# A change to a kernel

A Trainium2 kernel in raw Bass. Each change is traced through the code before it is run; then its result is given, and at the end why.

## The inputs

From the reference program:

~~~python
kernel_name = 'mk_hybrid_d2_jaxref_r8_0e72be'
~~~

The reference program's inputs, by name, type and shape:

~~~text
L0_attn_a_query: float32 [2, 1024, 256]
L0_attn_a_w_q: float32 [256, 2048]
L0_attn_a_b_q: float32 [2048]
L0_attn_a_w_k: float32 [256, 2048]
L0_attn_a_b_k: float32 [2048]
L0_attn_a_w_v: float32 [256, 2048]
L0_attn_a_b_v: float32 [2048]
L0_attn_a_w_o: float32 [2048, 256]
L0_attn_a_b_o: float32 [256]
L0_attn_b_Wk: float32 [256, 256]
L0_attn_b_Wv: float32 [256, 256]
L0_attn_b_Wo: float32 [256, 256]
L0_attn_b_ln_gamma: float32 [256]
L0_attn_b_ln_beta: float32 [256]
L0_ffn_w_gate_up: float32 [2048, 256]
L0_ffn_w_proj: float32 [256, 1024]
L1_attn_a_Wq: float32 [256, 256]
L1_attn_a_Wk: float32 [64, 256]
L1_attn_a_Wv: float32 [64, 256]
L1_attn_a_Wo: float32 [256, 256]
L1_attn_b_Wq: float32 [2048, 256]
L1_attn_b_Wk: float32 [2048, 256]
L1_attn_b_Wv: float32 [2048, 256]
L1_attn_b_Wo: float32 [256, 2048]
L1_ffn_SU_ug: float32 [256]
L1_ffn_SU_dp: float32 [1024]
L1_ffn_Wscale_ug: float32 [2048]
L1_ffn_Wscale_dp: float32 [256]
L1_ffn_W_up: float32 [1024, 256]
L1_ffn_W_gate: float32 [1024, 256]
L1_ffn_W_down: float32 [256, 1024]
~~~

## The kernel

This version passes the check below. Parts that the changes do not touch are left out, as marked.

~~~python
from contextlib import ExitStack
import concourse.bass as bass
from concourse import mybir
F32 = mybir.dt.float32
F32R = mybir.dt.float32r
BF16 = mybir.dt.bfloat16
ALU = mybir.AluOpType
ACT = mybir.ActivationFunctionType
AX = mybir.AxisListType
P = 128
BATCH, SEQ, D = 2, 1024, 256
TOK = BATCH * SEQ
NT = TOK // P
QT = SEQ // P
DC = D // P
LN_EPS = 1e-5
FLT_EPS = 2.0 ** -23
FF = 1024
FC = FF // P
HEADS = 16
DH = 128
BIG = 1e30
RAW = 12 * DH + 2 * D + 6
class Scope:
# ... lines 25 to 31 left out
    def sb(self, name, shape, dt=F32):
        return self.ctx.enter_context(self.nc.sbuf_tensor(f"{self.name}_{name}", shape, dt))
    def ps(self, name, shape, dt=F32):
        return self.ctx.enter_context(self.nc.psum_tensor(f"{self.name}_{name}", shape, dt))
    def sem(self, name):
        self.sems.append(self.nc.alloc_semaphore(f"{self.name}_{name}"))
        return self.sems[-1]
    def clear(self):
        for sem in self.sems:
# ... lines 41 to 45 left out
def layer_norm(nc, name, src, dst, consts, gamma_beta=None):
    split = isinstance(dst, list)
    with Scope(nc, name) as s:
        GT = 4
        NG = NT // GT
# ... lines 51 to 59 left out
        block = s.block()
# ... lines 61 to 88 left out
        def _(act):
            act.wait_ge(mv_done, NT)
            nc.scalar.activation(std[:, :], mv[:, :, 1], ACT.Sqrt, bias=consts["eps"][:, 0:1]).then_inc(std_done, 1)
            for g in range(NG):
                act.wait_ge(turn_done, g + 1)
                for c in range(DC):
# ... lines 95 to 97 left out
                    else:
                        op = nc.scalar.activation(out, turned[g % 2][c][:, :], ACT.Identity,
                                                  scale=gamma_beta[:, c:c + 1],
# ... lines 101 to 103 left out
        def _(pe):
            for g in range(NG):
                if g >= 2:
                    pe.wait_ge(low_done if split else copy_done, (g - 1) * DC)
                pe.wait_ge(xn_done, g * GT + GT)
                for c in range(DC):
                    for j in range(GT):
                        mm = nc.tensor.transpose(turned[g % 2][c][:, j * P:(j + 1) * P],
                                                 xn[g % 2][:, j, c * P:(c + 1) * P], consts["ident"][:, :])
                mm.then_inc(turn_done, 1)
def causal_attention(nc, name, X, consts, pack, cap_dram, slopes=None, out_bias=None, ternary=None):
# ... lines 115 to 122 left out
    with Scope(nc, name) as s:
        raw = s.sb("raw", [P, RAW])
        wqk = [[s.sb(f"wqk{e}{p}", [P, 4 * DH], F32R) for p in "hl"] for e in range(2)]
        wv = [s.sb(f"wv{p}", [P, DC, 2 * DH], F32R) for p in "hl"]
        wo = [[s.sb(f"wo{i}{p}", [P, 2, D], F32R) for p in "hl"] for i in range(2)]
        bqk = [s.sb(f"bqk{i}", [P, 4]) for i in range(2)]
        XT = [s.sb(f"XT{p}", [P, DC, SEQ], F32R) for p in "hl"]
        q = [[s.sb(f"q{i}{p}", [P, SEQ], F32R) for p in "hl"] for i in range(2)]
        k = [[s.sb(f"k{i}{p}", [P, SEQ], F32R) for p in "hl"] for i in range(2)]
        V = [[s.sb(f"V{i}{p}", [P, QT, 2 * DH], F32R) for p in "hl"] for i in range(2)]
# ... lines 133 to 158 left out
        S = [s.ps(f"S{i}", [P, SEQ]) for i in range(2)]
# ... lines 160 to 168 left out
        block = s.block()
        def others(U):
# ... lines 171 to 191 left out
            kind, g = ("pv", "o")[u % 2], (u - 4) // 2 % 4
            at = n if u >= 4 else n - 1
# ... lines 194 to 201 left out
        for U in range(-1, LAST):
# ... lines 203 to 224 left out
        def at(U):
# ... lines 226 to 339 left out
        def _(pe):
            def product(out, lhs, rhs, start=True, stop=True):
                nc.tensor.matmul(out, lhs[H], rhs[H], start=start, stop=False)
                nc.tensor.matmul(out, lhs[H], rhs[L], start=False, stop=False)
                return nc.tensor.matmul(out, lhs[L], rhs[H], start=False, stop=stop)
# ... lines 345 to 357 left out
            def turn(x):
                _, U, a = x
                u = U % QT
                if a == 0:
                    pe.wait_ge(exp_done, U + 1)
                for kt in range(4 * a, min(4 * a + 4, u + 1)):
                    mm = nc.tensor.transpose(bank(x)[:, (kt % 4) * P:(kt % 4 + 1) * P],
                                             prob[u % 4][:, kt * P:(kt + 1) * P], consts["ident"][:, :])
                return mm
            def use(x):
                kind, n, i = x
# ... lines 369 to 432 left out
        def _(act):
# ... lines 434 to 444 left out
            def high(x):
                kind, n, i = x
# ... lines 447 to 467 left out
            def scaled_out(x):
# ... lines 469 to 476 left out
                nc.scalar.activation(part[(i - 1) % 2][:, 1, :], bank(x)[:, D:2 * D], ACT.Copy,
                                     scale=rinv[:, c + 1:c + 2]).then_inc(o_out, 1)
            def exp(U):
# ... lines 480 to 483 left out
                nc.scalar.activation(prob[u % 4][:, 0:end], src[:, 0:end], ACT.Exp, bias=nmin[:, at(U):at(U) + 1],
                                     scale=-1.0, accum_out=rsum[:, at(U):at(U) + 1]).then_inc(exp_done, 1)
# ... lines 486 to 521 left out
        def _(dve):
# ... lines 523 to 532 left out
            def low(x):
                kind, n, i = x
# ... lines 535 to 585 left out
            def smallest(U):
# ... lines 587 to 589 left out
                if alibi:
# ... lines 591 to 595 left out
                    src, add = prob[u % 4][:, 0:end], slope[n % 2][:, 0:end]
                else:
                    src, add = S[u % 2][:, 0:end], cap[:, SEQ - end:SEQ]
# ... lines 599 to 634 left out
def ffn(nc, name, X, consts, w1, w2, rms, weights_in=None, convert=None):
    H, L = 0, 1
    GT = 4
    NG = NT // GT
    N = GT * P
    with Scope(nc, name) as s:
# ... lines 641 to 645 left out
        XT = [[s.sb(f"XT{i}{p}", [P, DC, N], F32R) for p in "hl"] for i in range(2)]
# ... lines 647 to 669 left out
        block = s.block()
        @block.tensor
        def _(pe):
            def product(out, terms, start, stop):
                for x, (lhs, rhs) in enumerate(terms):
                    mm = nc.tensor.matmul(out, lhs, rhs, start=start and x == 0, stop=stop and x == len(terms) - 1)
                return mm
# ... lines 677 to 691 left out
            def project(g, s):
                t, half = divmod(s, 2)
# ... lines 694 to 706 left out
            def turn(g, c):
                pe.wait_ge(xn_done, GT * (g + 1))
                if g:
                    pe.wait_ge(xl_done, DC * (g - 1) + c + 1)
                    if rms and g >= 2 and c == 0:
                        pe.wait_ge(msq_done, g - 1)
                for j in range(GT):
                    mm = nc.tensor.transpose(xp[c][:, j * P:(j + 1) * P], xn[:, j, c * P:(c + 1) * P],
                                             consts["ident"][:, :])
                mm.then_inc(xt_done, 1)
# ... lines 717 to 812 left out
        def _(dve):
# ... lines 814 to 867 left out
            for g in range(NG + 1):
                for f in range(FC):
# ... lines 870 to 885 left out
                    add = scaled_add if rms else plain_add
# ... lines 887 to 891 left out
def hadamard_weights(nc, name, consts, io, w1, w2):
    with Scope(nc, name) as s:
        NCOL = 512
# ... lines 895 to 903 left out
        w_in, dn_in, fold, mixed, done = (s.sem(x) for x in ("w_in", "dn_in", "fold", "mixed", "done"))
        block = s.block()
# ... lines 906 to 908 left out
        def _(sp):
            sp.dma_start(wdn[0][:, :, :], io["dn1"]).then_inc(dn_in, 16)
            sp.dma_start(wug[:, :, :], io["ug1"]).then_inc(w_in, 16)
            sp.dma_start(had[:, :, :], io["had"]).then_inc(w_in, 16)
            sp.dma_start(sc1[:, :], io["sc1"]).then_inc(w_in, 16)
            sp.dma_start(sc2[:, :], io["sc2"]).then_inc(w_in, 16)
            sp.dma_start(su[:, :], io["su"]).then_inc(w_in, 16)
        @block.tensor
        def _(pe):
            pe.wait_ge(w_in, 80)
            for k in range(n1 + n2):
                if k >= 2:
                    pe.wait_ge(done, k - 1)
                if k < n1:
                    ci, n = divmod(k, 2 * FF // NCOL)
# ... lines 924 to 934 left out
        def fold_chunks(pool):
            pool.wait_ge(dn_in, 16)
            for i, h in enumerate((1, 2, 4)):
# ... lines 938 to 941 left out
                nc.gpsimd.tensor_tensor(b[:, :, 0, :], a[:, :, 0, :], a[:, :, 1, :], ALU.add).then_inc(fold, 1)
                nc.gpsimd.tensor_tensor(b[:, :, 1, :], a[:, :, 0, :], a[:, :, 1, :], ALU.subtract).then_inc(fold, 1)
        @block.vector
        def _(dve):
            dve.wait_ge(w_in, 80)
            for k in range(n1 + n2):
# ... lines 948 to 951 left out
                if k < n1:
                    ci, n = divmod(k, 2 * FF // NCOL)
                    nc.vector.scalar_tensor_tensor(out[:, :], acc[k % 2][:, :], su[:, ci:ci + 1],
                                                   sc1[:, n * NCOL:(n + 1) * NCOL],
                                                   ALU.mult, ALU.mult).then_inc(done, 1)
                else:
                    c = 2 * (k - n1)
                    nc.vector.scalar_tensor_tensor(out[:, 0:D], acc[k % 2][:, 0:D], su[:, DC + c:DC + c + 1],
                                                   sc2[:, :], ALU.mult, ALU.mult).then_inc(half_done, 1)
                    nc.vector.scalar_tensor_tensor(out[:, D:2 * D], acc[k % 2][:, D:2 * D],
                                                   su[:, DC + c + 1:DC + c + 2], sc2[:, :],
                                                   ALU.mult, ALU.mult).then_inc(done, 1)
        def place(parts1, parts2, k):
            if k < n1:
                ci, n = divmod(k, 2 * FF // NCOL)
# ... lines 967 to 970 left out
        def _(act):
            for k in range(n1 + n2):
                act.wait_ge(done, k + 1)
                nc.scalar.activation(place(w1[0], w2[0], k), full[k % 2][:, :], ACT.Copy).then_inc(high_done, 1)
        @block.gpsimd
        def _(pool):
            fold_chunks(pool)
            for k in range(n1 + n2):
                pool.wait_ge(high_done, k + 1)
                nc.gpsimd.tensor_tensor(place(w1[1], w2[1], k), full[k % 2][:, :],
                                        place(w1[0], w2[0], k).bitcast(F32), ALU.subtract).then_inc(low_done, 1)
def rotary_features(nc, name, XT, jobs, table):
    with Scope(nc, name) as s:
        N = 512
# ... lines 985 to 992 left out
        w_in, pe_done, mul_done, add_done = (s.sem(x) for x in ("w_in", "pe", "mul", "add"))
        block = s.block()
        work = [(k, m, n) for k, job in enumerate(jobs) for m in range(job[3]) for n in range(TOK // N)]
        @block.sync
        def _(sp):
            sp.dma_start(cs[:, :, :], table).then_inc(w_in, 16)
            for k, job in enumerate(jobs):
                sp.dma_start(w_sb[k][:, :, :, :], job[1]).then_inc(w_in, 16)
        @block.tensor
        def _(pe):
            pe.wait_ge(w_in, 16 * (1 + len(jobs)))
            for i, (k, m, n) in enumerate(work):
                M = jobs[k][2]
                if i >= 2:
                    pe.wait_ge(mul_done, 2 * (i - 1))
                for v, bank in enumerate((pa, pb)):
                    for c in range(DC):
                        mm = nc.tensor.matmul(bank[i % 2][0:M, :], w_sb[k][:, v, c, m * M:(m + 1) * M],
                                              XT[:, c, n * N:(n + 1) * N], start=(c == 0), stop=(c == DC - 1))
                mm.then_inc(pe_done, 1)
        @block.vector
        def _(dve):
            dve.wait_ge(w_in, 16 * (1 + len(jobs)))
            for i, (k, m, n) in enumerate(work):
                M, pos = jobs[k][2], n * N % SEQ
                dve.wait_ge(pe_done, i + 1)
                if i >= 2:
                    dve.wait_ge(add_done, i - 1)
                nc.vector.tensor_tensor(ta[i % 2][0:M, :], pa[i % 2][0:M, :], cs[0:M, 0, pos:pos + N],
                                        ALU.mult).then_inc(mul_done, 1)
                nc.vector.tensor_tensor(tb[i % 2][0:M, :], pb[i % 2][0:M, :], cs[0:M, 1, pos:pos + N],
                                        ALU.mult).then_inc(mul_done, 1)
        @block.gpsimd
        def _(pool):
            for i, (k, m, n) in enumerate(work):
                dst, M = jobs[k][0], jobs[k][2]
                pool.wait_ge(mul_done, 2 * (i + 1))
                nc.gpsimd.tensor_tensor(dst[0:M, m, n * N:(n + 1) * N], ta[i % 2][0:M, :], tb[i % 2][0:M, :],
                                        ALU.add).then_inc(add_done, 1)
def project_tokens(nc, name, XT, w_dram, width, put):
    with Scope(nc, name) as s:
        w = s.sb("w", [P, DC, width])
        acc = [s.ps(f"acc{i}", [P, width]) for i in range(4)]
        w_in, pe_done, out_done = s.sem("w_in"), s.sem("pe"), s.sem("out")
        block = s.block()
        @block.sync
        def _(sp):
            sp.dma_start(w[:, :, :], w_dram).then_inc(w_in, 16)
        @block.tensor
        def _(pe):
            pe.wait_ge(w_in, 16)
            for t in range(NT):
                if t >= 4:
                    pe.wait_ge(out_done, t - 3)
                for c in range(DC):
                    mm = nc.tensor.matmul(acc[t % 4][:, :], XT[:, c, t * P:(t + 1) * P], w[:, c, :],
                                          start=(c == 0), stop=(c == DC - 1))
                mm.then_inc(pe_done, 1)
        @block.vector
        def _(dve):
            for t in range(NT):
                dve.wait_ge(pe_done, t + 1)
                put(t, acc[t % 4]).then_inc(out_done, 1)
def turn(nc, name, src, dst, consts, to_features):
    with Scope(nc, name) as s:
        bank = [s.ps(f"bank{i}", [P, 4 * P]) for i in range(4)]
        pe_done, out_done = s.sem("pe"), s.sem("out")
        block = s.block()
# ... lines 1061 to 1066 left out
        def _(pe):
            for i, (c, g) in enumerate(work):
                if i >= 4:
                    pe.wait_ge(out_done, i - 3)
                for j in range(4):
                    t = 4 * g + j
                    mm = nc.tensor.transpose(bank[i % 4][:, j * P:(j + 1) * P],
                                             tok(src, c, t) if to_features else feat(src, c, t), consts["ident"][:, :])
                mm.then_inc(pe_done, 1)
        @block.scalar
        def _(act):
            for i, (c, g) in enumerate(work):
                act.wait_ge(pe_done, i + 1)
                if to_features:
                    out = dst[:, c, g * 4 * P:(g + 1) * 4 * P]
                    nc.scalar.activation(out, bank[i % 4][:, :], ACT.Copy).then_inc(out_done, 1)
                else:
                    nc.scalar.activation(dst(c, g), bank[i % 4][:, :].rearrange("p (t n) -> p t n", n=P),
                                         ACT.Copy).then_inc(out_done, 1)
TERMS = [(0, 3), (1, 2), (2, 1)]
NROW = 48
def grouped_attention(nc, name, X, XT, consts, io):
    NKV, NQ, HD = 8, 4, 8
    NUNIT = BATCH * NKV
    scale = HD ** -0.5
    qs = nc.dram_tensor(f"{name}_qs", (3, NKV, HD, TOK // 512, NQ, 512), BF16, kind="Internal").ap()
    ks = nc.dram_tensor(f"{name}_ks", (3, NKV // 4, HD, 4, TOK), BF16, kind="Internal").ap()
    with Scope(nc, name) as o:
        AO = o.sb("AO", [P, NT, D])
        Vx = o.sb("Vx", [P, NT, NKV, 32])
        with Scope(nc, name + "p") as p:
# ... lines 1098 to 1100 left out
            with Scope(nc, name + "z") as z:
                zd = z.sem("zd")
                block = z.block()
                @block.gpsimd
                def _(pool):
                    nc.gpsimd.memset(Vx[:, :, :, HD:32], 0.0).then_inc(zd, 1)
                    pool.wait_ge(zd, 1)
                    nc.gpsimd.memset(Vx[:, :, :, HD:HD + 1], 1.0).then_inc(zd, 1)
# ... lines 1109 to 1111 left out
            with Scope(nc, name + "s") as s:
                N = 2048
                rem = [s.sb(f"rem{i}", [P, N]) for i in range(3)]
                part = [s.sb(f"part{i}", [P, 3, N], BF16) for i in range(3)]
                cast_done, rem_done, stored = s.sem("cast"), s.sem("rem"), s.sem("stored")
# ... lines 1117 to 1119 left out
                def _(act):
                    for k in range(3):
                        for i, (src, m, M) in enumerate(work):
                            if k:
                                act.wait_ge(rem_done, 3 * (k - 1) + i + 1)
                            x = rem[i][0:M, :] if k else src[0:M, m, :]
                            nc.scalar.activation(part[i][0:M, k, :], x, ACT.Copy).then_inc(cast_done, 1)
                @block.vector
                def _(dve):
                    for k in range(2):
                        for i, (src, m, M) in enumerate(work):
                            dve.wait_ge(cast_done, 3 * k + i + 1)
                            x = rem[i][0:M, :] if k else src[0:M, m, :]
                            nc.vector.tensor_tensor(rem[i][0:M, :], x, part[i][0:M, k, :],
                                                    ALU.subtract).then_inc(rem_done, 1)
                @block.sync
                def _(sp):
                    for k in range(3):
                        for i, (src, m, M) in enumerate(work):
                            sp.wait_ge(cast_done, 3 * k + i + 1)
                            if i == 2:
                                sp.dma_start(ks[k], part[i][0:M, k, :]).then_inc(stored, 16)
                                continue
                            for t in range(TOK // 512):
                                sp.dma_start(qs[k, 4 * m:4 * m + 4, :, t], part[i][:, k, t * 512:(t + 1) * 512]
                                             ).then_inc(stored, 16)
                    sp.wait_ge(stored, 16 * (3 + 3 * 2 * (TOK // 512)))
        with Scope(nc, name + "m") as s:
# ... lines 1148 to 1152 left out
            ROWS, SLOTS = 64, 3
            Q = [s.sb(f"Q{i}", [P, 2, NQ, 512], BF16) for i in range(SLOTS)]
            K = [s.sb(f"K{i}", [P, SEQ], BF16) for i in range(SLOTS)]
# ... lines 1156 to 1163 left out
            Eb = s.ps("E", [P, 3, 512])
# ... lines 1165 to 1168 left out
            s_done, e_done, pv_done, o_out = s.sem("s_done"), s.sem("e_done"), s.sem("pv_done"), s.sem("o_out")
# ... lines 1170 to 1179 left out
            for h in range(NH):
                for half in range(2 * QT):
                    at = (10, 11, 12, 13)[half] if half < 4 else 2 * half + 7
# ... lines 1183 to 1193 left out
            def _(pool):
                for i in range(SLOTS):
                    for g in range(2):
                        pool.dma_start(K[i][g * ROWS + NROW:g * ROWS + NROW + 3, :], io["krows"]).then_inc(ones_in, 16)
                def load(n):
                    b, kv = divmod(n, NKV)
                    cols = slice(b * SEQ, (b + 1) * SEQ)
                    for g in range(2):
                        at = g * ROWS
                        for q, w in TERMS:
                            rows = slice(at, at + w * HD)
                            pool.dma_start(K[n % SLOTS][rows, :], ks[0:w, kv // 4, :, kv % 4, cols]
                                           ).then_inc(q_in[n % SLOTS], 16)
                            pool.dma_start(Q[n % SLOTS][rows, :, :, :],
                                           qs[q:q + 1, kv, :, 2 * b:2 * b + 2].rearrange("o d t s n -> o d (t s n)")
                                           .broadcast_to([w, HD, 2 * NQ * 512])).then_inc(q_in[n % SLOTS], 16)
                            at += w * HD
                def split(h):
# ... lines 1212 to 1216 left out
                    nc.gpsimd.tensor_tensor(mrem[:, 0, :], mT[:, :], mpart[:, 0, :],
                                            ALU.subtract).then_inc(split_done, 1)
# ... lines 1219 to 1221 left out
                    nc.gpsimd.tensor_tensor(mrem[:, 1, :], mrem[:, 0, :], mpart[:, 1, :],
                                            ALU.subtract).then_inc(split_done, 1)
# ... lines 1224 to 1234 left out
            def _(sp):
                for h in range(NH):
                    n, _, _, qh = place(h)
                    for x in range(3):
                        sp.wait_ge(split_done, 5 * h + 2 * x + 1)
                        for g in range(2):
                            row = g * ROWS + NROW + x
                            sp.dma_start(Q[n % SLOTS][row:row + 1, qh, 2 * g:2 * g + 2, :]
                                         .rearrange("o s (t n) -> o (s t) n", n=P),
                                         mpart[8 * g:8 * g + 8, x, :]).then_inc(max_in, 16)
            @block.tensor
            def _(pe):
                def item(x):
                    kind, h, r = x
# ... lines 1249 to 1253 left out
                    if kind == "row":
                        slot, q0 = r // 4, r % 4 * P
                        if qh == 0 and r == 0:
                            pe.wait_ge(q_in[n % SLOTS], 16 * 12 * (n // SLOTS + 1))
                        for x in range(2):
                            at = x * ROWS
# ... lines 1260 to 1265 left out
                        mm = nc.tensor.transpose(out[0:4 * NQ, 0:P], nm[h % 2][:, :], consts["ident"][:, :])
# ... lines 1267 to 1272 left out
                def key_scores(g):
                    if g >= 2:
                        pe.wait_ge(e_done, g - 1)
                    for e in range(*groups[g]):
# ... lines 1277 to 1281 left out
                        rows = slice(j % 2 * ROWS, j % 2 * ROWS + NROW + 3)
# ... lines 1283 to 1285 left out
                def values(h, kt, half):
# ... lines 1287 to 1291 left out
                    if half == 0:
                        pe.wait_ge(e_done, group_of[k * NQ + NQ - 1] + 1)
                    for j in range(NQ):
                        mm = nc.tensor.matmul(Ob[32 * j:32 * j + 32, cols], Vx[:, b * QT + kt, kv, :],
                                              pr[:, (k * NQ + j) % NR, cols],
                                              start=(kt == 0 and half == 0), stop=(kt == QT - 1),
                                              skip_group_check=True)
# ... lines 1299 to 1308 left out
            def _(act):
                def copy_o(h):
# ... lines 1311 to 1313 left out
                    nc.scalar.activation(Ot[:, :], Ob[:, :], ACT.Copy).then_inc(o_out, 1)
                copied = 0
                for g, (a, b) in enumerate(groups):
# ... lines 1317 to 1320 left out
                    nc.scalar.activation(pr[:, a % NR:a % NR + b - a, :].rearrange("p a n -> p (a n)"),
                                         Eb[:, a % 3:a % 3 + b - a, :].rearrange("p a n -> p (a n)"),
                                         ACT.Exp, scale=scale).then_inc(e_done, 1)
# ... lines 1324 to 1328 left out
            def _(dve):
                for x in items:
                    kind, h, r = x
# ... lines 1332 to 1334 left out
                    dve.wait_ge(m_done, i + 1)
                    if kind == "row":
                        nc.vector.tensor_reduce(nm[h % 2][:, r:r + 1], src[:, :], AX.X, ALU.max,
                                                negate=True).then_inc(m_read, 1)
                    elif kind == "max":
                        if h >= 1:
                            dve.wait_ge(split_done, 5 * h)
                        nc.vector.tensor_copy(mT[:, :], src[0:4 * NQ, 0:P]).then_inc(turned_out, 1)
                        dve.wait_ge(turned_out, h + 1)
                        dve.sem_inc(m_read, 1)
                    else:
                        heads = src[:, 0:512].rearrange("p (q j e) -> p q j e", q=4, j=NQ)
                        if h >= 1:
                            dve.wait_ge(m_read, no["out", h - 1, 0] + 1)
                        nc.vector.reciprocal(rinv[:, :, :], heads[:, :, :, HD]).then_inc(ri_done, 1)
                        dve.wait_ge(ri_done, h + 1)
                        t0 = b * QT + qh * 4
                        out = AO[:, t0:t0 + 4, kv * NQ * HD:(kv + 1) * NQ * HD]
                        nc.vector.tensor_tensor(out.rearrange("p q (j d) -> p q j d", d=HD), heads[:, :, :, 0:HD],
                                                rinv[:, :, :].unsqueeze(3).broadcast_to([P, 4, NQ, HD]),
                                                ALU.mult).then_inc(m_read, 1)
        turn(nc, name + "t", AO, XT, consts, True)
        project_tokens(nc, name + "o", XT, io["wo1"], D, lambda t, ps: nc.vector.tensor_tensor(
# ... lines 1358 to 1510 stand in the diff
def keep_weights(nc, scope, name, kept, tiles):
    kept_done = scope.sem("kept")
    with Scope(nc, name) as s:
        block = s.block()
        @block.sync
        def _(sp):
            for dst, tile in zip(kept, tiles):
                sp.dma_start(dst, tile.rearrange("p c n -> p (c n)").bitcast(F32)).then_inc(kept_done, 16)
    return kept_done
def settle(nc, scope, name, sem, value):
    with Scope(nc, name) as s:
        block = s.block()
        @block.sync
        def _(sp):
            sp.wait_ge(sem, value)
    scope.clear()
def fetch_weights(nc, scope, name, kept, tiles):
    back_in = scope.sem("back_in")
    with Scope(nc, name) as s:
        block = s.block()
        @block.sync
        def _(sp):
            for src, tile in zip(kept, tiles):
                sp.dma_start(tile.rearrange("p c n -> p (c n)").bitcast(F32), src).then_inc(back_in, 16)
    scope.ctx.callback(scope.clear)
    return back_in
def program(nc, io, out):
    with Scope(nc, "all") as s:
        X = s.sb("X", [P, NT, D])
        ident = s.sb("ident", [P, P])
# ... lines 1541 to 1544 left out
        minus_half = s.sb("minus_half", [P, NT])
        consts = {"gamma_beta": gamma_beta, "ident": ident, "eps": eps, "ones": ones, "group": group,
                  "minus_half": minus_half}
        with Scope(nc, "load") as l:
# ... lines 1549 to 1551 left out
            def _(sp):
                sp.dma_start(X[:, :, :], io["x"]).then_inc(x_in, 16)
                sp.dma_start(ident[:, :], io["ident"]).then_inc(x_in, 16)
                sp.dma_start(group[:, :], io["group"]).then_inc(x_in, 16)
                sp.dma_start(gamma_beta[:, :], io["gamma_beta"]).then_inc(x_in, 16)
                sp.wait_ge(x_in, 64)
            @block.gpsimd
            def _(pool):
                nc.gpsimd.memset(eps[:, 0:1], LN_EPS).then_inc(made, 1)
                nc.gpsimd.memset(eps[:, 1:2], FLT_EPS).then_inc(made, 1)
                nc.gpsimd.memset(ones[:, :], 1.0).then_inc(made, 1)
                nc.gpsimd.memset(minus_half[:, :], -0.5).then_inc(made, 1)
        def parts(scope, name, shape):
            return [scope.sb(name + p, shape, F32R) for p in "hl"]
        with Scope(nc, "tern") as t:
# ... lines 1567 to 1575 left out
            with Scope(nc, "s3") as o:
                XT = o.sb("XT", [P, DC, TOK])
# ... lines 1578 to 1580 left out
        with Scope(nc, "s5") as o:
            XT = o.sb("XT", [P, DC, TOK])
            layer_norm(nc, "ln5", X, XT, consts)
            grouped_attention(nc, "ga5", X, XT, consts, io)
        kept = [nc.dram_tensor(f"kept{i}", (P, n), F32, kind="Internal").ap()
                for i, n in enumerate((DC * 2 * FF, DC * 2 * FF, FC * D, FC * D))]
# ... lines 1587 to 1603 left out
            def _(sp):
                sp.dma_start(out, X[:, :, :]).then_inc(saved, 16)
                sp.wait_ge(saved, 16)
def kernel(**inputs):
# ... lines 1608 to 1611 left out
    np = _np
# ... lines 1613 to 1631 left out
    arrays = {
        "x": np.ascontiguousarray(a["L0_attn_a_query"].reshape(NT, P, D).transpose(1, 0, 2)),
        "ident": np.eye(P, dtype=f32),
        "cap0": np.concatenate([np.zeros((P, SEQ - P), f32), np.where(key > query, 1e10, 0.0).astype(f32)], axis=1),
        "cap1": np.concatenate([np.full((P, SEQ - P), -1024.0, f32),
                                np.where(key > query, BIG, -1024.0).astype(f32)], axis=1),
        "slopes": -slopes[:, None] * np.arange(SEQ, dtype=f32)[None, :],
# ... lines 1639 to 1641 left out
        "bo": np.ascontiguousarray(np.broadcast_to(a["L0_attn_a_b_o"], (P, D))),
        "gu0": np.ascontiguousarray(chunks(a["L0_ffn_w_gate_up"].T).reshape(P, -1)),
        "pr0": np.ascontiguousarray(chunks(a["L0_ffn_w_proj"].T).reshape(P, -1)),
    }
    import ml_dtypes as _ml
    bf16 = _ml.bfloat16
    arrays["group"] = np.where(key // 64 == query // 64, 1.0 / 64, 0.0).astype(bf16)
    def rope(width):
        inv = (1.0 / f32(10000.0) ** (np.arange(width // 2, dtype=f32) / f32(width // 2))).astype(f32)
        ang = np.arange(SEQ, dtype=f32)[None, :] * inv[np.arange(P) % (width // 2)][:, None]
        sign = np.where(np.arange(P) % width < width // 2, -1.0, 1.0).astype(f32)[:, None]
        return np.ascontiguousarray(np.stack([np.cos(ang), np.sin(ang) * sign], axis=1).astype(f32))
    spread = np.arange(P) // 4 % 8
    q_order = np.arange(256).reshape(8, 2, 2, 8).transpose(0, 3, 2, 1).ravel()
    k_order = np.arange(64).reshape(2, 4, 8).transpose(0, 2, 1).ravel()
    def rotary(w, width, order=slice(None)):
        wt = w.T
        swapped = wt.reshape(D, -1, 2, width // 2)[:, :, ::-1, :].reshape(D, -1)[:, order]
        wt = wt[:, order]
        return np.ascontiguousarray(np.stack([chunks(wt), chunks(swapped)], axis=1))
    h = np.array([[1]], f32)
    while len(h) < P:
        h = np.block([[h, h], [h, -h]]).astype(f32)
    same = key // 16 == query // 16
    arrays.update({
        "gamma_beta": np.ascontiguousarray(np.concatenate(
            [a["L0_attn_b_ln_gamma"].reshape(DC, P).T, a["L0_attn_b_ln_beta"].reshape(DC, P).T], axis=1)),
# ... lines 1669 to 1676 stand in the diff
        "wo1": np.ascontiguousarray(chunks(a["L1_attn_a_Wo"].T)),
        "krows": np.ones((3, SEQ), bf16),
        "had": np.ascontiguousarray(np.stack([h / 16, -h / 16, h / 32, h / 32], axis=1).astype(f32)),
        "ug1": np.ascontiguousarray(np.concatenate([chunks(a["L1_ffn_W_gate"].T), chunks(a["L1_ffn_W_up"].T)], axis=2)),
        "dn1": np.ascontiguousarray(chunks(a["L1_ffn_W_down"].T)),
        "sc1": np.ascontiguousarray(np.broadcast_to(
            np.concatenate([a["L1_ffn_Wscale_ug"][FF:], a["L1_ffn_Wscale_ug"][:FF]]), (P, 2 * FF))),
        "sc2": np.ascontiguousarray(np.broadcast_to(a["L1_ffn_Wscale_dp"], (P, D))),
        "su": np.ascontiguousarray(np.concatenate(
            [a["L1_ffn_SU_ug"].reshape(DC, P).T, a["L1_ffn_SU_dp"].reshape(FC, P).T], axis=1)),
        "pack1": pack(a["L1_attn_b_Wq"].T, a["L1_attn_b_Wk"].T, a["L1_attn_b_Wv"].T, a["L1_attn_b_Wo"].T,
                      zeros, zeros, zeros),
    })
    nc = _bacc.Bacc("TRN2", target_bir_lowering=False, num_devices=1)
    io = {k: nc.dram_tensor(f"in_{k}", v.shape, _mybir.dt.from_np(v.dtype), kind="ExternalInput").ap()
          for k, v in arrays.items()}
    out = nc.dram_tensor("out_0", (P, NT, D), F32, kind="ExternalOutput").ap()
    program(nc, io, out)
    r = _run(nc, [{f"in_{k}": v for k, v in arrays.items()}], core_ids=[0])
    y = r.results[0]["out_0"]
    return np.ascontiguousarray(y.transpose(1, 0, 2)).reshape(BATCH, SEQ, D)
~~~

## The check

Each version is built for the chip and then run in the instruction-level simulator with its race detector on. The run must end, and the outputs must be finite and agree with the reference within bounds. A version can fail by a data race, a semaphore race, a deadlock, NaN or inf, wrong values, a read of memory that it has not written, or a refusal by the build. The simulator fills memory that was never written with NaN and refuses most reads of bytes that still belong to an earlier tile.

## Change 1, to the kernel above

~~~diff
--- before.py
+++ after.py
@@ -1358,153 +1358,174 @@
             X[:, t, :], ps[:, :], X[:, t, :], ALU.add))
 def delta_rule(nc, name, X, XT, consts, io):
     C = 16
-    NC = P // C
+    B = 2 * C
+    NB = SEQ // B
+    NS = SEQ // C
     NCH = BATCH * DC
+    GB = 4
+    NG = NB // GB
+    QB = 8
     with Scope(nc, name) as o:
+        Zt = o.sb("Zt", [P, NT, D])
         kT = o.sb("kT", [P, DC, TOK])
-        KV = o.sb("KV", [P, NT, DC, 2, P])
         rotary_features(nc, name + "r", XT, [(kT, io["wk0"], P, 2)], io["rope0"])
-        project_tokens(nc, name + "v", XT, io["wv0"], D, lambda t, ps: nc.vector.tensor_copy(
-            KV[:, t, :, 1, :], ps[:, :].rearrange("p (c n) -> p c n", n=P)))
-        turn(nc, name + "k", kT, lambda c, g: KV[:, 4 * g:4 * g + 4, c, 0, :], consts, False)
+        zd = nc.dram_tensor(f"{name}_zd", (BATCH, NB, 2, C, D), F32, kind="Internal").ap()
         with Scope(nc, name + "m") as s:
-            masks = s.sb("masks", [P, NC])
-            hm = s.sb("hm", [P, 2, P])
-            MK = [s.sb(f"MK{i}", [P, NC, P]) for i in range(2)]
-            AB = [[s.sb(f"AB{i}{q}", [P, NC, 2, P]) for q in range(NCH)] for i in range(2)]
-            W = [[s.sb(f"W{q}{i}", [P, P]) for i in range(2)] for q in range(NCH)]
-            WB = [s.sb(f"WB{q}", [P, P]) for q in range(NCH)]
-            U = [s.ps(f"U{q}", [P, 4 * P]) for q in range(NCH)]
-            Z = [s.ps(f"Z{i}", [P, NCH, P]) for i in range(2)]
-            PP = [s.ps(f"PP{i}", [P, 2, 2, P]) for i in range(2)]
-            m_in = s.sem("m_in")
-            mk_done = s.sem("mk_done")
-            pp_done = s.sem("pp_done")
-            ab_done = s.sem("ab_done")
-            w_done = s.sem("w_done")
-            wb_done = s.sem("wb_done")
-            u_done = s.sem("u_done")
-            z_done = s.sem("z_done")
-            z_out = s.sem("z_out")
+            wv = s.sb("wv", [P, DC, D])
+            half = s.sb("half", [P, 2])
+            hm = s.sb("hm", [P, P])
+            V = s.sb("V", [P, NB, P])
+            K = [s.sb(f"K{i}", [P, NB, P]) for i in range(2)]
+            Zc = [s.sb(f"Zc{i}", [P, NB, P]) for i in range(2)]
+            E = s.sb("E", [P, P])
+            W = [s.sb(f"W{b}", [P, DC, P]) for b in range(BATCH)]
+            Wp = [s.ps(f"Wp{b}", [P, DC, 512]) for b in range(BATCH)]
+            Zp = [s.ps(f"Zp{i}", [P, 512]) for i in range(2)]
+            VB, KB = s.ps("VB", [P, GB * P]), s.ps("KB", [P, GB * P])
+            w_in, m_in = s.sem("w_in"), s.sem("m_in")
+            vb_full, kb_full = s.sem("vb_full"), s.sem("kb_full")
+            v_done, k_done = s.sem("v_done"), s.sem("k_done")
+            z_done, e_done, u_done, w_done, z_out = (
+                [s.sem(f"{x}{b}") for b in range(BATCH)] for x in ("z_done", "e_done", "u_done", "w_done", "z_out"))
+            stored = [[s.sem(f"stored{b}{k}") for k in range(NB // QB)] for b in range(BATCH)]
+            zt_in = s.sem("zt_in")
             block = s.block()
-            NS = NC * NCH
-            NP = NCH * NC // 2
-            PC = NC // 2
+            def rows(b, c):
+                return slice(B * (DC * b + c), B * (DC * b + c) + B)
+            def half_rows(b):
+                return slice(B * DC * b, B * DC * (b + 1))
+            def store(eng, b, k):
+                eng.wait_ge(z_out[b], 2 * QB * (k + 1))
+                for c in range(DC):
+                    for par in range(2):
+                        at = B * (DC * b + c) + C * par
+                        eng.dma_start(zd[b, k * QB:(k + 1) * QB, par, :, c * P:(c + 1) * P].rearrange("r k n -> k r n"),
+                                      Zc[par][at:at + C, k * QB:(k + 1) * QB, :]).then_inc(stored[b][k], 16)
             @block.sync
             def _(sp):
-                sp.dma_start(masks[:, :], io["chunk"]).then_inc(m_in, 16)
-                sp.dma_start(hm[:, :, :], io["hm"]).then_inc(m_in, 16)
+                sp.dma_start(hm[:, :], io["hm"]).then_inc(m_in, 16)
+                sp.dma_start(half[:, :], io["half"]).then_inc(m_in, 16)
+                sp.dma_start(wv[:, :, :], io["wv0"]).then_inc(w_in, 16)
+                for k in range(NB // QB):
+                    store(sp, 0, k)
+                    for b in range(BATCH):
+                        sp.wait_ge(stored[b][k], 16 * 2 * DC)
+                        t = b * QT + k * QB * B // P
+                        n = QB * B // P
+                        sp.dma_start(Zt[:, t:t + n, :],
+                                     zd[b, k * QB:(k + 1) * QB].rearrange("(t r) h k n -> (r h k) t n", t=n)
+                                     ).then_inc(zt_in, 16)
+                sp.wait_ge(zt_in, 16 * BATCH * (NB // QB))
+            @block.gpsimd
+            def _(pool):
+                for k in range(NB // QB):
+                    store(pool, 1, k)
+            @block.tensor
+            def _(pe):
+                def tokens(b, blk):
+                    return slice(b * SEQ + blk * B, b * SEQ + (blk + 1) * B)
+                def build_k(n, j):
+                    if n >= 1 and j == 0:
+                        pe.wait_ge(k_done, 2 * n)
+                    for b in range(BATCH):
+                        for c in range(DC):
+                            mm = nc.tensor.matmul(KB[rows(b, c), j * P:(j + 1) * P],
+                                                  kT[:, c, tokens(b, GB * n + j)], consts["ident"][:, :],
+                                                  start=True, stop=True)
+                    if j == GB - 1:
+                        mm.then_inc(kb_full, 1)
+                def build_v(n, j):
+                    if n >= 1 and j == 0:
+                        pe.wait_ge(v_done, n)
+                    for ci in range(DC):
+                        for b in range(BATCH):
+                            for c in range(DC):
+                                mm = nc.tensor.matmul(VB[rows(b, c), j * P:(j + 1) * P],
+                                                      XT[:, ci, tokens(b, GB * n + j)], wv[:, ci, c * P:(c + 1) * P],
+                                                      start=(ci == 0), stop=(ci == DC - 1), skip_group_check=True)
+                    if j == GB - 1:
+                        mm.then_inc(vb_full, 1)
+                for b in range(BATCH):
+                    for c in range(DC):
+                        mm = nc.tensor.matmul(Wp[b][:, c, 0:P], consts["ident"][:, :], consts["ident"][:, :],
+                                              start=True, stop=True)
+                    mm.then_inc(u_done[b], 1)
+                pe.wait_ge(w_in, 16)
+                for j in range(GB):
+                    build_k(0, j)
+                    build_v(0, j)
+                for t in range(NS):
+                    blk, par = divmod(t, 2)
+                    for b in range(BATCH):
+                        pe.wait_ge(w_done[b], t + 1)
+                        if t >= 2:
+                            pe.wait_ge(z_out[b], t - 1)
+                        for c in range(DC):
+                            mm = nc.tensor.matmul(Zp[t % 2][rows(b, c), 0:P], kT[:, c, tokens(b, blk)], W[b][:, c, :],
+                                                  start=True, stop=True, skip_group_check=True)
+                        mm.then_inc(z_done[b], 1)
+                    n, at = divmod(t, 2 * GB)
+                    if n + 1 < NG:
+                        if at < GB:
+                            build_k(n + 1, at)
+                        else:
+                            build_v(n + 1, at - GB)
+                    if t == NS - 1:
+                        continue
+                    for b in range(BATCH):
+                        pe.wait_ge(e_done[b], t + 1)
+                        if t % (2 * GB) == 0:
+                            pe.wait_ge(k_done, 2 * n + 2)
+                        for c in range(DC):
+                            mm = nc.tensor.matmul(Wp[b][:, c, 0:P], K[par][rows(b, c), blk, :], E[rows(b, c), :],
+                                                  start=False, stop=True, skip_group_check=True)
+                        mm.then_inc(u_done[b], 1)
             @block.scalar
             def _(act):
-                act.sem_inc(z_out, 2)
+                def copy_k(n):
+                    act.wait_ge(kb_full, n + 1)
+                    for par in range(2):
+                        nc.scalar.activation(K[par][:, GB * n:GB * (n + 1), :].rearrange("p g n -> p (g n)"), KB[:, :],
+                                             ACT.Copy, scale=half[:, par:par + 1]).then_inc(k_done, 1)
+                def copy_v(n):
+                    act.wait_ge(vb_full, n + 1)
+                    nc.scalar.activation(V[:, GB * n:GB * (n + 1), :].rearrange("p g n -> p (g n)"), VB[:, :],
+                                         ACT.Copy).then_inc(v_done, 1)
                 act.wait_ge(m_in, 32)
-                def mask_k(t, q):
-                    b, c = divmod(q, DC)
-                    if not (isinstance(t, int) and t == 0 and q < 2):
-                        act.wait_ge(pp_done, t * NP + PC * (q - 1))
-                    for j in range(NC):
-                        nc.scalar.activation(MK[q % 2][:, j, :],
-                                             KV[:, bass.ds(t + b * QT, 1), c, 0, :].rearrange("p a n -> p (a n)"),
-                                             ACT.Copy, scale=masks[:, j:j + 1]).then_inc(mk_done, 1)
-                def copy_z(t, slot):
-                    act.wait_ge(z_done, t + 1)
+                copy_k(0)
+                copy_v(0)
+                for t in range(NS):
+                    blk, par = divmod(t, 2)
                     for b in range(BATCH):
-                        op = nc.scalar.activation(XT[:, :, bass.ds(t * P + b * SEQ, P)],
-                                                  Z[slot][:, b * DC:(b + 1) * DC, :], ACT.Copy)
-                    op.then_inc(z_out, 1)
-                for q in range(NCH):
-                    mask_k(0, q)
-                with act.Fori(0, QT // 2 - 1) as i:
-                    for slot in range(2):
-                        for q in range(NCH):
-                            mask_k(i * 2 + (slot + 1), q)
-                        copy_z(i * 2 + slot, slot)
-                for q in range(NCH):
-                    mask_k(QT - 1, q)
-                copy_z(QT - 2, 0)
-                copy_z(QT - 1, 1)
-            @block.gpsimd
-            def _(pool):
-                def tile(t, slot):
-                    pool.wait_ge(ab_done, t * NP + NP)
-                    for j in range(NC):
-                        for q in range(NCH):
-                            pool.wait_ge(w_done, t * NS + (j * NCH + q + 1))
-                            nc.gpsimd.tensor_tensor(WB[q][:, :], W[q][j % 2][:, :], AB[slot][q][:, j, 1, :],
-                                                    ALU.add).then_inc(wb_done, 1)
-                with pool.Fori(0, QT // 2) as i:
-                    for slot in range(2):
-                        tile(i * 2 + slot, slot)
-            @block.tensor
-            def _(pe):
-                def product(t, p):
-                    q, pair = divmod(p, PC)
-                    b, c = divmod(q, DC)
-                    pe.wait_ge(mk_done, t * (NCH * NC) + (q * NC + 2 * pair + 2))
-                    if not (isinstance(t, int) and t == 0 and p < 2):
-                        pe.wait_ge(ab_done, t * NP + (p - 1))
-                    for e in range(2):
-                        mm = nc.tensor.matmul(PP[p % 2][:, e, :, :], MK[q % 2][:, 2 * pair + e, :],
-                                              KV[:, bass.ds(t + b * QT, 1), c, :, :].rearrange("p a v n -> p (a v n)"),
-                                              start=True, stop=True)
-                    mm.then_inc(pp_done, 1)
-                def tile(t, slot, following):
-                    pe.wait_ge(z_out, t + 1)
-                    pe.wait_ge(ab_done, t * NP + NP)
-                    for j in range(NC):
-                        for q in range(NCH):
-                            b, c = divmod(q, DC)
-                            pe.wait_ge(w_done, t * NS + (j * NCH + q + 1))
-                            z = nc.tensor.matmul(Z[slot][:, q, j * C:(j + 1) * C], W[q][j % 2][:, :],
-                                                 kT[:, c, bass.ds(t * P + (b * SEQ + j * C), C)],
-                                                 start=True, stop=True)
-                            if j == NC - 1 and q == NCH - 1:
-                                z.then_inc(z_done, 1)
-                            nc.tensor.matmul(U[q][:, 0:P], AB[slot][q][:, j, 0, :], W[q][j % 2][:, :],
-                                             start=True, stop=True).then_inc(u_done, 1)
-                        if following:
-                            product(t + 1, 2 * j)
-                            product(t + 1, 2 * j + 1)
-                for p in range(NP):
-                    product(0, p)
-                with pe.Fori(0, QT // 2 - 1) as i:
-                    for slot in range(2):
-                        tile(i * 2 + slot, slot, True)
-                tile(QT - 2, 0, True)
-                tile(QT - 1, 1, False)
+                        act.wait_ge(*((e_done[b], t + 1) if t < NS - 1 else (z_done[b], NS)))
+                        nc.scalar.activation(Zc[par][half_rows(b), blk, :], Zp[t % 2][half_rows(b), 0:P],
+                                             ACT.Copy).then_inc(z_out[b], 1)
+                    n, at = divmod(t, 2 * GB)
+                    if n + 1 < NG:
+                        if at == GB - 1:
+                            copy_k(n + 1)
+                        if at == 2 * GB - 1:
+                            copy_v(n + 1)
             @block.vector
             def _(dve):
+                def masked(b, t):
+                    dve.wait_ge(u_done[b], t + 1)
+                    nc.vector.tensor_tensor(W[b][:, :, :], Wp[b][:, :, 0:P],
+                                            hm[:, :].unsqueeze(1).broadcast_to([P, DC, P]),
+                                            ALU.mult).then_inc(w_done[b], 1)
                 dve.wait_ge(m_in, 32)
-                for q in range(NCH):
-                    nc.vector.tensor_copy(W[q][0][:, :], consts["ident"][:, :]).then_inc(w_done, 1)
-                def masked(t, slot, p):
-                    q, pair = divmod(p, PC)
-                    dve.wait_ge(pp_done, t * NP + (p + 1))
-                    nc.vector.tensor_tensor(AB[slot][q][:, 2 * pair:2 * pair + 2, :, :].rearrange("p j v n -> p j (v n)"),
-                                            PP[p % 2][:, :, :, :].rearrange("p j v n -> p j (v n)"),
-                                            hm[:, :, :].rearrange("p v n -> p (v n)").unsqueeze(1)
-                                            .broadcast_to([P, 2, 2 * P]),
-                                            ALU.mult).then_inc(ab_done, 1)
-                def tile(t, slot, following):
-                    for j in range(NC):
-                        for q in range(NCH):
-                            dve.wait_ge(u_done, t * NS + (j * NCH + q + 1))
-                            dve.wait_ge(wb_done, t * NS + (j * NCH + q + 1))
-                            nc.vector.tensor_tensor(W[q][(j + 1) % 2][:, :], U[q][:, 0:P], WB[q][:, :],
-                                                    ALU.add).then_inc(w_done, 1)
-                        if following:
-                            masked(t + 1, 1 - slot, 2 * j)
-                            masked(t + 1, 1 - slot, 2 * j + 1)
-                for p in range(NP):
-                    masked(0, 0, p)
-                with dve.Fori(0, QT // 2 - 1) as i:
-                    for slot in range(2):
-                        tile(i * 2 + slot, slot, True)
-                tile(QT - 2, 0, True)
-                tile(QT - 1, 1, False)
-    with Scope(nc, name + "n") as o:
-        Zt = o.sb("Zt", [P, NT, D])
-        turn(nc, name + "z", XT, lambda c, g: Zt[:, 4 * g:4 * g + 4, c * P:(c + 1) * P], consts, False)
+                for b in range(BATCH):
+                    masked(b, 0)
+                for t in range(NS - 1):
+                    blk = t // 2
+                    if t % (2 * GB) == 0:
+                        dve.wait_ge(v_done, t // (2 * GB) + 1)
+                    for b in range(BATCH):
+                        dve.wait_ge(z_done[b], t + 1)
+                        nc.vector.tensor_tensor(E[half_rows(b), :], V[half_rows(b), blk, :],
+                                                Zp[t % 2][half_rows(b), 0:P], ALU.subtract).then_inc(e_done[b], 1)
+                    for b in range(BATCH):
+                        masked(b, t + 1)
         layer_norm(nc, name + "l", Zt, XT, consts, consts["gamma_beta"])
     project_tokens(nc, name + "o", XT, io["wo0"], D, lambda t, ps: nc.vector.tensor_tensor(
         X[:, t, :], ps[:, :], X[:, t, :], ALU.add))
@@ -1669,8 +1690,8 @@
         "rope0": rope(16), "wk0": rotary(a["L0_attn_b_Wk"], 16),
         "wv0": np.ascontiguousarray(chunks(a["L0_attn_b_Wv"].T)),
         "wo0": np.ascontiguousarray(chunks(a["L0_attn_b_Wo"].T)),
-        "chunk": (np.arange(P)[:, None] // 16 == np.arange(8)[None, :]).astype(f32),
-        "hm": np.ascontiguousarray(np.stack([same * f32(-2.0 / 256), same * f32(2.0 / 256)], axis=1).astype(f32)),
+        "half": (np.arange(P)[:, None] % 32 // 16 == np.arange(2)[None, :]).astype(f32) * f32(2.0 / 256),
+        "hm": same.astype(f32),
         "rope1": rope(8)[spread], "wq1": rotary(a["L1_attn_a_Wq"], 8, q_order),
         "wk1": rotary(a["L1_attn_a_Wk"], 8, k_order),
         "wv1": np.ascontiguousarray(chunks(a["L1_attn_a_Wv"].T)),
~~~

### Trace

1. The diff, hunk by hunk.
   - Constants: B=32, NB=32, NS=64, NCH unused, GB=4, NG=8, QB=8.
   - Buffers: `KV`, `masks`, `MK`, `AB`, `WB`, `U`, `Z` and `PP` go. `Zt`, DRAM `zd`, `wv`, `half`, `hm`, `V`, `K`, `Zc`, `E`, `W`, `Wp`, `Zp`, `VB` and `KB` come.
   - Semaphores: new per-batch sets plus `stored[b][k]` and `zt_in`.
   - SP and Pool: both store `Zc` to `zd`; SP reloads `Zt`.
   - PE, ACT and DVE: rewritten as static loops of 64 steps. `project_tokens` for V and both `turn` calls go.
   - `layer_norm` now runs inside scope `o`.
   - Host arrays: `chunk` becomes `half`, and `hm` becomes one mask.

2. Space. PSUM: `Wp` 2×4 KiB = 4 banks, `Zp` 2, `VB` 1, `KB` 1, so exactly 8. Each `Wp[b][:, c, :]` is one 2 KiB bank. SBUF in the main scope before: kT 16 + KV 32 + MK 8 + AB 64 + W/WB 6 + about 1 = 127 KiB. After: Zt 16 + kT 16 + V 16 + K 32 + Zc 32 + wv 2 + W 2 + about 1 = 117 KiB. It shrinks. The layer norm now has kT beside it, yet stays far under that peak.

3. Is the arithmetic the same? Old: W starts at identity, Z = k·W with the old W, and W += mask(-2/256 kᵀk)W + mask(2/256 kᵀv). New: `Wp` += K[par]ᵀ·E with E = V - Z, K scaled by 2/256 and zeroed outside one 16-token half; W = Wp∘hm. W is block diagonal, so mask(KᵀK W) equals mask(KᵀK)W. The off-block part of `Wp` never feeds back, because only the masked `W` is read. The forms agree.

4. PSUM accumulation. The first writes to `Wp[b][:, c, 0:P]` are identity products with `start=True`, covering all four quadrants and columns 0..127. Every later one is `start=False` into the same columns. Does another `start=True` clear those bits? The Trainium skill's PSUM page puts the clear at one bank × the quadrants written; no other tensor shares the bank. In `build_v`, ci=0 starts all four (b,c), then ci=1 accumulates. The four lie in different quadrants (0, 32, 64, 96), so one start does not clear another's sum. The next j begins after j is finished. This closes.

5. Row tiles. The update uses `K[par][rows(b, c), blk, :]` and `E[rows(b, c), :]`, starting at 0, 32, 64 and 96. The skill's TensorE page allows those four starts. Two row tiles of one mode writing one bank and quadrant with nothing to order them would collide, but c=0 and c=1 go to different banks of `Wp[b]`, and b picks another tensor. The Z products are column tiles with all 128 contraction rows, which may share a bank.

6. The W loop by hand. Initially `u_done[b]`=1; `masked(b,0)` waits 1 and makes `w_done[b]`=1. PE t=0 waits `w_done`≥1, makes `z_done[b]`=1. DVE waits 1, writes E, `e_done[b]`=1; PE waits 1, updates, `u_done`=2; `masked(b,1)` waits 2. Middle t=30: 31, 31, 31, then 32. Last: at t=62 `u_done` reaches 64, `masked(b,63)` gives `w_done`=64, PE at t=63 waits 64, then `continue`. ACT waits `z_done`≥64 there. Counts match.
   Could `W[b]` be overwritten while Z(t) reads it? `masked(b,t+1)` needs the update that follows Z(t) in PE order, and matmuls complete in order. E at t+1 waits on `z_done` t+2, later than the update reading the old E. `Wp[b]` is rewritten only after PE has met `w_done[b]`≥t+1, which covers DVE's read of it.

7. `Zp[t%2]`. PE at t≥2 waits `z_out[b]`≥t-1, which is ACT's copy of t-2, itself behind `e_done[b]`, hence behind DVE's read. Is there a bank conflict while PE writes rows 64..127 and DVE reads rows 0..63? Same bank, but different quadrants; the PSUM page measured that as clean. ACT on one half beside DVE on the other is the same case. ACT and DVE on one half are ordered by `e_done[b]`.

8. K and V refill. `build_k(1,0)` at t=0 waits `k_done`≥2 from `copy_k(0)`. `build_k(1,3)` at t=3 raises `kb_full` to 2 before PE waits on `e_done`, and ACT's `copy_k(1)` follows its t=3 copies. At t=8 PE waits `k_done`≥4: met. `build_v(1,0)` at t=4 waits `v_done`≥1; `vb_full`=2 arrives at t=7, `copy_v(1)` follows ACT's t=7, and DVE waits `v_done`≥2 at t=8. ACT's t=7 needs only `e_done`=8, already issued, so no cycle. Last group: PE's t=56 waits `k_done`≥16 and DVE waits `v_done`≥8; both totals match. ACT writes blocks outside those in use, so no bytes overlap.

9. Stores. `store` waits `z_out[b]`≥16(k+1): steps through 16k+15, blocks 8k..8k+7, both parities. Last is 64, matching 64 copies. Source rows are `at:at+16`, the same half that par selects; destination [16,8,128] has the same shape. Each `stored[b][k]` takes 4×16=64, and SP waits 64, the full total, so no partial count can satisfy it. b=1 comes from Pool, which does not depend on SP.
   Reload: `(t r) h k n` with t=2, r=4 gives 4·2·16=128 partitions, token r·32+h·16+k, at uniform stride D. `Zt` slots b·8+2k and +1 cover all 16. `zt_in` totals 8×16=128 and is waited. All `Zt` bytes are written before `layer_norm`.

10. First reads and operands. `half` and `hm` lie behind `m_in`≥32, with two DMAs on it; `wv` lies behind `w_in`≥16 before `build_v`. `kT` comes from rotary and XT from the preceding norm. `half` is (128,2) fp32, `hm` (128,128) fp32. DVE takes one PSUM input per instruction, with SBUF operands of E starting together at 0 or 64. Pool touches no PSUM. Does `Scope.clear` release the roughly 25 semaphores? Those lines are left out.

11. Weighing. No fault follows from the printed lines. The riskiest new access is PE writing one half of `Zp[t%2]` beside engines reading the other, closed by the quadrant split of `half_rows(b)` and by `pe.wait_ge(z_out[b], t - 1)`. Residual risks are a builder rule about operands at partition 96 or a detector coarser than quadrants. A pass is expected.

Verdict before the run: it passes the check (chance of passing: 82 in 100).

### Result

The version passed the check. It also gave the right result on a Trainium2 chip.

## Why change 1 passed

A near version failed with a semaphore race:

~~~text
SemaphoreRace: Pool (I-16414) increments semaphore 182:dr3m_stored1 from 64 to 80 and is not ordered after SP (I-16377)'s wait for it >= 64, which can be met by Pool (I-16409) (incremented it to 16), Pool (I-16410) (incremented it to 32), Pool (I-16411) (incremented it to 48), Pool (I-16412) (incremented it to 64) and also by Pool (I-16410) (incremented it to 32), Pool (I-16411) (incremented it to 48), Pool (I-16412) (incremented it to 64) and this update: on hardware the wait may pass after either.
~~~

From that version to this one:

~~~diff
--- before.py
+++ after.py
@@ -1388,5 +1388,6 @@
             z_done, e_done, u_done, w_done, z_out = (
                 [s.sem(f"{x}{b}") for b in range(BATCH)] for x in ("z_done", "e_done", "u_done", "w_done", "z_out"))
-            stored, zt_in = [s.sem(f"stored{b}") for b in range(BATCH)], s.sem("zt_in")
+            stored = [[s.sem(f"stored{b}{k}") for k in range(NB // QB)] for b in range(BATCH)]
+            zt_in = s.sem("zt_in")
             block = s.block()
             def rows(b, c):
@@ -1400,5 +1401,5 @@
                         at = B * (DC * b + c) + C * par
                         eng.dma_start(zd[b, k * QB:(k + 1) * QB, par, :, c * P:(c + 1) * P].rearrange("r k n -> k r n"),
-                                      Zc[par][at:at + C, k * QB:(k + 1) * QB, :]).then_inc(stored[b], 16)
+                                      Zc[par][at:at + C, k * QB:(k + 1) * QB, :]).then_inc(stored[b][k], 16)
             @block.sync
             def _(sp):
@@ -1409,5 +1410,5 @@
                     store(sp, 0, k)
                     for b in range(BATCH):
-                        sp.wait_ge(stored[b], 16 * 2 * DC * (k + 1))
+                        sp.wait_ge(stored[b][k], 16 * 2 * DC)
                         t = b * QT + k * QB * B // P
                         n = QB * B // P
~~~

The easiest place to break is the count on the `zd` stores. Pool issues batch 1's stores and SP waits for them before reloading `Zt`, while nothing makes Pool wait for SP.

The near version used one `stored[b]` per batch and waited for `16 * 2 * DC * (k + 1)`, which is 64 at k=0. Its run shows Pool's four k=0 stores (I-16409 to I-16412) taking `stored1` to 64, and I-16414 taking it from 64 to 80. That last update is ordered neither after SP's wait I-16377 nor after the increment of I-16409, so increments of the next group can stand in for a missing one of I-16409. Batch 0 lacks this hazard, since SP issues those stores itself after its own wait.

Now `stored[b][k]` receives exactly 2·DC = 4 increments of 16, and SP waits for `16 * 2 * DC` = 64, the full total. No other DMA can fill it. The rule is in the message, and the Trainium skill's DMA page agrees: only the full count means landed, and two DMAs in flight on one semaphore can satisfy a wait early.

Elsewhere `pe.wait_ge(z_out[b], t - 1)` guards `Zp[t % 2]`, and the halves 0..63 and 64..127 keep engines in different quadrants.

The trace in hindsight. The forecast was right. Step 9 decided it: each `stored[b][k]` takes 4×16=64, SP waits for 64, "so no partial count can satisfy it", and Pool "does not depend on SP". Those are the facts on which the near version failed. Step 11 ranked `Zp` as riskiest instead, which is a matter of ranking.

Step 10 left `Scope.clear` open because its lines are left out. The simulator pass settles that and the detector doubt of step 11 for the simulator, and the build accepted the operands at partition 96. The chip run gave the right result as well.

To carry over. When one engine issues groups of DMAs and another waits for each group, check whether the issuer can start the next group before that wait passes and without itself waiting for the earlier group to land. If it can, groups that can be in flight together need semaphores of their own, each waited at its full total, or a wait that orders the issuer after the earlier group.
